# A change to a kernel

A Trainium2 kernel in raw Bass. Each change is traced through the code before it is run; then its result is given, and at the end why.

## The inputs

From the reference program:

~~~python
kernel_name = 'mk_vit_tower_d1_tok_img1024_r4_2068d8'
~~~

The reference program's inputs, by name, type and shape:

~~~text
x: float32 [64, 256, 64, 2]
L0_tok_log_dt: float32 [256]
L0_tok_inv_A_real: float32 [256, 64]
L0_tok_A_imag: float32 [256, 64]
L0_tok_B_ri: float32 [256, 64, 2]
L0_attn_Wq: float32 [256, 256]
L0_attn_bq: float32 [256]
L0_attn_Wk: float32 [256, 256]
L0_attn_bk: float32 [256]
L0_attn_Wv: float32 [256, 256]
L0_attn_bv: float32 [256]
L0_attn_Wo: float32 [256, 256]
L0_attn_bo: float32 [256]
L0_ffn_router_w: float32 [8, 256]
L0_ffn_w1: float32 [8, 256, 1024]
L0_ffn_w2: float32 [8, 1024, 256]
~~~

## The kernel

This version passes the check below. Parts that the changes do not touch are left out, as marked.

~~~python
import numpy as np
import concourse.bass as bass
from concourse import mybir
from contextlib import ExitStack
FP32 = mybir.dt.float32
BF16 = mybir.dt.bfloat16
U32 = mybir.dt.uint32
ALU = mybir.AluOpType
ACT = mybir.ActivationFunctionType
AX = mybir.AxisListType
B, T, H = 64, 256, 256
NS = 64
NH, HS = 16, 16
HD = HS // 2
E, F, TOPK = 8, 1024, 2
N = B * T
CAP = int(1.25 * N * TOPK / E) + 1
P = 128
CAPP = (CAP + P - 1) // P * P
ROWS = E * CAPP
TAG = 65536.0
RW = 272
GATE, TAGC = H, H + E
DROP = 1.0e6
EPS = 1e-5
NEG = -3.0e38
def settle(engine, passed):
    engine.sem_inc(passed, 1)
def token_mixer(nc, h0, buf, cT, log_dt, inv_a, a_imag, b_ri):
    PAIRS = T // 2
    K0 = 32
    LV = [32, 64, 128]
    TOFF = {32: 0, 64: 32, 128: 96}
    GP, BODY = 4, 8
    ITER = PAIRS // BODY
    CREDIT = 12
    ZR = ROWS // ITER
    with ExitStack() as ctx:
        sb = lambda n, s, d=FP32: ctx.enter_context(nc.sbuf_tensor(n, s, d))
        sem = lambda n: ctx.enter_context(nc.semaphore(n))
        c_in = sb("c_in", [P, 2, GP, 2, 2 * B])
        par = sb("par", [P, 5, PAIRS])
        sc = sb("sc", [P, 8, PAIRS])
        dpow = sb("dpow", [P, 2, 8, PAIRS])
        first = sb("first", [P, PAIRS, 2, K0])
        tmp = sb("tmp", [P, 2, PAIRS, K0 // 2])
        gen = sb("gen", [P, BODY, 2, T])
        cross = sb("cross", [P, BODY, 2, 224])
        mixed = sb("mixed", [P, 4, 2, T])
        zero = sb("zero", [P, ZR * RW // P])
        ps = ctx.enter_context(nc.psum_tensor("ps_mix", [P, 4, 2, T], FP32))
        passed = sem("passed")
        par_in = sem("par_in")
        c_loaded = [sem(f"c_loaded{g}") for g in range(2)]
        chain = sem("mix_chain")
        exps = sem("mix_exps")
        zero_set = sem("zero_set")
        c_zeroed = sem("c_zeroed")
        zero_out = sem("zero_out")
        first_ready = sem("first_ready")
        base_ready = sem("base_ready")
        cross_ready = sem("cross_ready")
        gen_ready = sem("gen_ready")
        pe_done = sem("mix_pe_done")
        evac_a = sem("mix_evac_act")
        evac_v = sem("mix_evac_dve")
        stored = [sem(f"mix_stored{k}") for k in range(4)]
        block = ctx.enter_context(nc.Block())
        h0v = h0.rearrange("(c hp q) l -> hp c (q l)", c=B, hp=2)
        bufv = buf.rearrange("r w -> (r w)")
        def clear_rows(sp, i):
            sp.dma_start(bufv[bass.ds(i * ZR * RW, ZR * RW)].rearrange("(p n) -> p n", p=P), zero[:])\
              .then_inc(zero_out, 16)
        def load_c(sp, g, first_pair):
            for hp in range(2):
                sp.dma_start(c_in[NS * hp:NS * hp + NS, g, :, :, B * hp:B * hp + B],
                             cT[NS * hp:NS * hp + NS, bass.ds(first_pair, GP)]).then_inc(c_loaded[g], 16)
        def store(sp, t, first_pair):
            for hp in range(2):
                sp.dma_start(h0v[hp, :, bass.ds(first_pair * T, 2 * T)],
                             mixed[B * hp:B * hp + B, t].rearrange("c q l -> c (q l)")).then_inc(stored[t], 16)
        @block.sync
        def _(sp):
            for k, src in enumerate((log_dt, inv_a, a_imag)):
                sp.dma_start(par[:, k, :], src).then_inc(par_in, 16)
            sp.dma_start(par[:, 3:5, :], b_ri).then_inc(par_in, 16)
            for count in (*stored, evac_a, evac_v):
                sp.sem_inc(count, 1)
            sp.wait_ge(c_zeroed, 1)
            for g in range(2):
                load_c(sp, g, g * GP)
            sp.wait_ge(zero_set, 1)
            with sp.Fori(0, ITER - 1) as i:
                for t in range(4):
                    if t % 2 == 0:
                        sp.wait_ge(evac_a, 2 * i + t // 2 + 2)
                    else:
                        sp.wait_ge(evac_v, 2 * i + t // 2 + 2)
                    settle(sp, passed)
                    store(sp, t, i * BODY + 2 * t)
                    if t % 2 == 1:
                        g = t // 2
                        sp.wait_ge(pe_done, 4 * i + 2 * g + 2)
                        settle(sp, passed)
                        load_c(sp, g, (i + 1) * BODY + g * GP)
                clear_rows(sp, i)
            i = ITER - 1
            clear_rows(sp, i)
            for t in range(4):
                sp.wait_ge(evac_a if t % 2 == 0 else evac_v, 2 * i + t // 2 + 2)
                store(sp, t, i * BODY + 2 * t)
            for t in range(4):
                sp.wait_ge(stored[t], 32 * ITER + 1)
            sp.wait_ge(zero_out, 16 * ITER)
        @block.gpsimd
        def _(pool):
            nc.gpsimd.memset(c_in[:], 0.0).then_inc(c_zeroed, 1)
            nc.gpsimd.memset(zero[:], 0.0).then_inc(zero_set, 1)
            pool.wait_ge(first_ready, 1)
            def base(i, g):
                for q in range(g * GP, (g + 1) * GP):
                    nc.gpsimd.tensor_copy(gen[:, q, :, 0:K0], first[:, bass.ds(i * BODY + q, 1)]
                                          .rearrange("p o r l -> p (o r) l")).then_inc(base_ready, 1)
            for g in range(2):
                base(0, g)
            with pool.Fori(0, ITER - 1) as i:
                for g in range(2):
                    pool.wait_ge(pe_done, 4 * i + 2 * g + 2)
                    settle(pool, passed)
                    base(i + 1, g)
        @block.scalar
        def _(act):
            act.wait_ge(par_in, 64)
            nc.scalar.activation(sc[:, 0, :], par[:, 0, :], ACT.Exp).then_inc(exps, 1)
            nc.scalar.activation(sc[:, 1, :], par[:, 1, :], ACT.Exp).then_inc(exps, 1)
            act.wait_ge(first_ready, 1)
            def crosses(i, g):
                for j, k in enumerate(LV):
                    for q in range(g * GP, (g + 1) * GP):
                        if j == 0:
                            act.wait_ge(gen_ready, i * 24 + g * 12)
                            src = first[:, bass.ds(i * BODY + q, 1)].rearrange("p o r l -> p (o r) l")
                        else:
                            act.wait_ge(gen_ready, i * 24 + CREDIT + g * 12 + (j - 1) * 4 + q % GP + 1)
                            src = gen[:, q, :, 0:k]
                        nc.scalar.activation(cross[:, q, :, TOFF[k]:TOFF[k] + k], src, ACT.Copy,
                                             scale=dpow[:, 1, 5 + j, bass.ds(i * BODY + q, 1)])\
                            .then_inc(cross_ready, 1)
            def copy_out(i, t):
                act.wait_ge(pe_done, 4 * i + t + 1)
                act.wait_ge(stored[t], 32 * i + 1)
                nc.scalar.activation(mixed[:, t], ps[:, t],
                                     ACT.Copy).then_inc(evac_a, 1)
            crosses(0, 0)
            crosses(0, 1)
            copy_out(0, 0)
            with act.Fori(1, ITER) as i:
                crosses(i, 0)
                copy_out(i - 1, 2)
                crosses(i, 1)
                copy_out(i, 0)
            copy_out(ITER - 1, 2)
        @block.vector
        def _(dve):
            steps = [0]
            def link(ins):
                steps[0] += 1
                ins.then_inc(chain, 1)
                dve.wait_ge(chain, steps[0])
# ... lines 170 to 209 left out
            def doublings(i, g):
                for j, k in enumerate(LV):
                    for q in range(g * GP, (g + 1) * GP):
                        if j == 0:
                            dve.wait_ge(base_ready, i * BODY + q + 1)
                        dve.wait_ge(cross_ready, i * 24 + g * 12 + j * 4 + q % GP + 1)
                        dr = dpow[:, 0, 5 + j, bass.ds(i * BODY + q, 1)]
                        c = cross[:, q, :, TOFF[k]:TOFF[k] + k]
                        v.scalar_tensor_tensor(gen[:, q, 0, k:2 * k], gen[:, q, 0, 0:k], dr, c[:, 1],
                                               ALU.mult, ALU.add)
                        v.scalar_tensor_tensor(gen[:, q, 1, k:2 * k], gen[:, q, 1, 0:k], dr, c[:, 0],
                                               ALU.mult, ALU.subtract).then_inc(gen_ready, 1)
            def copy_out(i, t):
                dve.wait_ge(pe_done, 4 * i + t + 1)
                dve.wait_ge(stored[t], 32 * i + 1)
                v.tensor_copy(mixed[:, t], ps[:, t])\
                    .then_inc(evac_v, 1)
# ... lines 227 to 236 left out
        def _(pe):
            with pe.Fori(0, ITER) as i:
                for t in range(4):
                    g = t // 2
                    if t % 2 == 0:
                        pe.wait_ge(c_loaded[g], 32 * (i + 1))
                        pe.wait_ge(evac_a, 2 * i + t // 2 + 1)
                    else:
                        pe.wait_ge(evac_v, 2 * i + t // 2 + 1)
                    pe.wait_ge(gen_ready, 24 * i + CREDIT + g * 12 + 8 + (2 * t + 1) % 4 + 1)
                    for pp in range(2):
                        q = 2 * t + pp
                        for ri in range(2):
                            last = nc.tensor.matmul(ps[:, t, pp, :], c_in[:, g, q % GP, ri, :],
                                                    gen[:, q, ri, :], start=(ri == 0), stop=(ri == 1))
                    last.then_inc(pe_done, 1)
def attention_and_routing(nc, h0, buf, out, parts, w_qk, w_v, w_o, router, b_qk, b_v, b_o, rope,
                          masks, idents, ones, consts):
    SLABS = NH // 2
    KS = 6 * HD
    KM = KS + 3
    J = T // P
    with ExitStack() as ctx:
        sb = lambda n, s, d=FP32: ctx.enter_context(nc.sbuf_tensor(n, s, d))
        sem = lambda n: ctx.enter_context(nc.semaphore(n))
        sem2 = lambda n: [ctx.enter_context(nc.semaphore(f"{n}{p}")) for p in range(2)]
# ... lines 263 to 284 left out
        xT = sb("xT", [P, 2, T])
# ... lines 286 to 321 left out
        psm = ctx.enter_context(nc.psum_tensor("psm", [P, 2, 512], FP32))
        pse = ctx.enter_context(nc.psum_tensor("pse", [P, 2, 2, 512], FP32))
        psa = ctx.enter_context(nc.psum_tensor("psa", [P, 512], FP32))
        psb = ctx.enter_context(nc.psum_tensor("psb", [P, 512], FP32))
        passed = sem("passed")
# ... lines 327 to 334 left out
        xT_ready = sem("xT_ready")
# ... lines 336 to 377 left out
        block = ctx.enter_context(nc.Block())
        def pipeline(engine, step):
            for b in range(-3, 4):
                step(0, b)
            with engine.Fori(1, B // 4 - 1) as i:
                for p in range(4):
                    step(i, p)
            for b in range(B - 4, B + 1):
                step(0, b)
        def stages(i, p):
            if not isinstance(i, int):
                return True, True, True, True
            return 0 <= p < B, 0 <= p + 1 < B, 0 <= p + 3 < B, 0 <= p - 1 < B
        def num(i, p, k=0):
            return i * 4 + (p + k + 1)
        def pairs(i, p, k):
            return i * 2 + ((p + k) // 2 + 1)
        def first(i, p, k=0):
            return isinstance(i, int) and p + k < 0
# ... lines 397 to 412 left out
            def rows_of(dram, i, p):
                return dram[bass.ds(i * (4 * T) + p * T, T), :].rearrange("(j q) h -> q j h", j=J)
# ... lines 415 to 463 left out
        @block.scalar
        def _(act):
            act.wait_ge(w_in, 16 * 21)
            copy = lambda dst_, bank, done: nc.scalar.activation(
                dst_[:].rearrange("q a t -> q (a t)"), bank[:], ACT.Copy).then_inc(done, 1)
            def step(i, p):
                s3, s2, s1, r = stages(i, p)
                n = num(i, p)
                def exps(k):
                    act.wait_ge(e_pe, 6 * (n - 1) + k + 1)
                    if not first(i, p, -1):
                        act.wait_ge(pv_pe, 2 * (n - 1))
                    nc.scalar.activation(pt[:, k, :], pse[:, k % 2].rearrange("q a t -> q (a t)"),
                                         ACT.Exp).then_inc(e_exp, 1)
                def weighted(half):
                    act.wait_ge(pv_pe, 2 * (n - 1) + half + 1)
                    copy(ov, psb, ov_ready)
                if s3:
                    exps(0)
                    exps(1)
                if r:
                    act.wait_ge(dif_ready, num(i, p, -1))
                    nc.scalar.activation(ex[:], dif[:], ACT.Exp).then_inc(ex_ready, 1)
                if s3:
                    exps(2)
                    exps(3)
                    weighted(0)
                    exps(4)
                    exps(5)
                    weighted(1)
                if s1:
                    act.wait_ge(xT_pe, num(i, p, 3))
                    copy(xT, psa, xT_ready)
                if s3:
                    act.wait_ge(yT_pe, n)
                    copy(yT, psb, yT_ready)
                    act.wait_ge(x2T_pe, n)
                    copy(x2T, psb, x2T_ready)
            pipeline(act, step)
        @block.gpsimd
        def _(pool):
# ... lines 505 to 516 left out
            pool.wait_ge(fixed, 8)
            def rsqrt(k, var_sem, out_sem, count):
                pool.wait_ge(var_sem, count)
                g_.tensor_tensor(rstd[:, k], rstd[:, k], halfneg[:], ALU.pow).then_inc(out_sem, 1)
            def step(i, p):
# ... lines 522 to 535 left out
                if s1:
# ... lines 537 to 543 left out
                    pool.wait_ge(q_rot, n)
                    g_.tensor_tensor(qk[:, 0], rc[:, 0, 0], rc[:, 0, 1], ALU.subtract).then_inc(pool_chain, 1)
                if s3:
                    rsqrt(1, var2, rstd2, num(i, p))
                if s1:
                    pool.wait_ge(k_rot, n)
                    g_.tensor_tensor(qk[:, 1], rc[:, 1, 0], rc[:, 1, 1], ALU.subtract).then_inc(pool_chain, 1)
                    pool.wait_ge(pool_chain, c + 2)
                    if not first(i, p, 2):
                        pool.wait_ge(parts_out, 16 * (n - 1))
                    g_.tensor_tensor(split[:, 0], qk[:], zeros[:], ALU.add).then_inc(pool_chain, 1)
                    pool.wait_ge(pool_chain, c + 3)
                    g_.tensor_tensor(rest[:], qk[:], split[:, 0], ALU.subtract).then_inc(pool_chain, 1)
                    pool.wait_ge(pool_chain, c + 4)
                    g_.tensor_tensor(split[:, 1], rest[:], zeros[:], ALU.add).then_inc(pool_chain, 1)
# ... lines 559 to 571 left out
        def _(dve):
# ... lines 573 to 575 left out
            COUNT = 64
            def step(i, p):
                s3, s2, s1, r = stages(i, p)
                used = [0]
                def link(ins):
                    used[0] += 1
                    ins.then_inc(dchain, 1)
                    dve.wait_ge(dchain, COUNT * (num(i, p) + 2) + used[0])
                def bc(ap):
                    return ap.unsqueeze(2).to_broadcast([P, J, E])
                def moments(x, k, done):
                    for j in range(J):
                        link(v.bn_stats(stats[:, k, j], x[:, j]))
                    for j in range(J):
                        settle(dve, passed)
                        link(v.bn_aggr(mv[:, k, j], stats[:, k, j]))
                    v.tensor_scalar(rstd[:, k], mv[:, k, :, 1], EPS, None, ALU.add).then_inc(done, 1)
                def normalise(dst_, x, k, done):
                    for j in range(J):
                        last = v.tensor_scalar(dst_[:, j], x[:, j], mv[:, k, j, 0:1], rstd[:, k, j:j + 1],
                                               ALU.subtract, ALU.mult)
                    last.then_inc(done, 1)
                n3, m = num(i, p, 3), (p + 3) % 2
                n, q = num(i, p, -1), (p - 1) % 2
                def choose():
# ... lines 601 to 610 left out
                    v.tensor_tensor(chosen[:], oh[:, 0], oh[:, 1], ALU.add).then_inc(chosen_ready, 1)
                    v.tensor_tensor(dif[:], top[:, 1], top[:, 0], ALU.subtract).then_inc(dif_ready, 1)
                def place():
                    dve.wait_ge(rank_pe, n)
# ... lines 615 to 632 left out
                    link(v.tensor_copy(xa[:, q, :, TAGC], tagc[:]))
                    v.tensor_scalar(tagc[:], tagc[:], -float(T), None, ALU.add).then_inc(slot_ready, 1)
                def divide(half):
                    dve.wait_ge(ovT_pe, 2 * (num(i, p) - 1) + half + 1)
                    ot = psa[:].rearrange("q (c h w) -> q c h w", c=4, h=4)
                    link(v.reciprocal(rsum[:, half], ot[:, :, :, HS]))
                    for a in range(2):
                        yy = y[:, :, half * P + a * 64:half * P + a * 64 + 64]\
                            .rearrange("q j (h w) -> q j h w", h=4)
                        last = v.tensor_tensor(yy, ot[:, a * J:(a + 1) * J, :, 0:HS],
                                               rsum[:, half, a * J:(a + 1) * J].unsqueeze(3)
                                               .to_broadcast([P, J, 4, HS]), ALU.mult)
                    last.then_inc(y_ready, 1)
                def maxima(k):
                    dve.wait_ge(m_pe, 12 * num(i, p) + k + 1)
                    j, g, s0, ns = fills[k]
                    v.tensor_reduce(nmax[:, j, g, s0:s0 + ns],
                                    psm[:, k % 2].rearrange("q (s t) -> q s t", s=ns),
                                    AX.X, ALU.max, negate=True).then_inc(m_red, 1)
                def rotate(x, pe_done, done):
                    dve.wait_ge(pe_done, n3)
                    if not first(i, p, 2):
                        dve.wait_ge(pool_chain, 5 * (n3 - 1))
                    for half in range(2):
                        last = v.scalar_tensor_tensor(rc[:, x, half], psa[:, half * T:(half + 1) * T],
                                                      bqk[:, 2 * x + half:2 * x + half + 1],
                                                      rot[:, x, half], ALU.add, ALU.mult)
                    last.then_inc(done, 1)
                def some(ks):
                    if s2:
                        for k in ks:
                            maxima(k)
# ... lines 665 to 686 left out
                if s2:
# ... lines 688 to 693 left out
                    link(v.tensor_copy(msplit[:, 1], mrest[:]))
                    v.tensor_tensor(msplit[:, 2], mrest[:], msplit[:, 1], ALU.subtract).then_inc(nT_ready, 1)
                if s1:
                    rotate(0, q_pe, q_rot)
# ... lines 698 to 727 left out
        def _(pe):
# ... lines 729 to 731 left out
            def transposes(dst_, src, done):
                for kc in range(2):
                    for j in range(J):
                        last = nc.tensor.transpose(dst_[:, (kc * J + j) * P:(kc * J + j + 1) * P],
                                                   src[:, j, kc * P:(kc + 1) * P], ident[:])
                last.then_inc(done, 1)
            def step(i, p):
                s3, s2, s1, r = stages(i, p)
                n = num(i, p)
                def scores_t(k):
# ... lines 742 to 755 left out
                    for g in range(2):
                        last = mm(pse[:, k % 2, g].rearrange("q (s t) -> q s t", s=ns)[:, :, 0:P], identb[:],
                                  mask[:, 1, 0:ns], start=False, stop=True)
                    last.then_inc(e_pe, 1)
                def weigh(half, a):
                    pe.wait_ge(e_exp, 6 * (n - 1) + 3 * half + 2 + a)
                    p1 = pt[:, 3 * half].rearrange("q (g s t) -> q g s t", g=2, s=4)
                    p0 = pt[:, 3 * half + 1 + a].rearrange("q (g s t) -> q g s t", g=2, s=2)
# ... lines 764 to 774 left out
                    if a == 1:
                        last.then_inc(pv_pe, 1)
                def turn_sums(half):
                    pe.wait_ge(ov_ready, 2 * (n - 1) + half + 1)
                    for a in range(2):
                        for j in range(J):
                            c = a * J + j
                            last = nc.tensor.transpose(psa[:, c * P:(c + 1) * P], ov[:, a, j * P:(j + 1) * P],
                                                       ident[:])
                    last.then_inc(ovT_pe, 1)
                def scores(k):
                    if k == 0:
# ... lines 787 to 796 left out
                    mm(psm[:, k % 2].rearrange("q (s t) -> q s t", s=ns)[:, :, w - P:w], identb[:],
                       mask[:, 0, 0:ns], start=False, stop=True).then_inc(m_pe, 1)
                def some(ks):
                    if s2:
                        for k in ks:
                            scores(k)
                def project(x, done):
                    for half in range(2):
                        for kc in range(2):
                            last = mm(psa[:, half * T:(half + 1) * T],
                                      wqk[:, kc, (2 * x + half) * P:(2 * x + half + 1) * P], xT[:, kc],
                                      start=(kc == 0), stop=(kc == 1))
                    last.then_inc(done, 1)
                def by_token(dst_, xt, w, done):
                    width = w.shape[2]
                    for j in range(J):
                        for kc in range(2):
                            last = mm(dst_[:, j * width:(j + 1) * width], xt[:, kc, j * P:(j + 1) * P],
                                      w[:, kc], start=(kc == 0), stop=(kc == 1))
                    last.then_inc(done, 1)
                def counts():
                    pe.wait_ge(chosen_ready, num(i, p, -1))
                    if isinstance(i, int) and p + 2 >= B:
                        pe.wait_ge(v_ready, B)
                    else:
                        pe.wait_ge(v_ready, num(i, p, 2))
                    mm(psa[:, 0:E], tri[:], chosen[:, 0], start=True, stop=True)
                    mm(psa[:, E:2 * E], tri[:], chosen[:, 1], start=True, stop=False)
                    mm(psa[:, E:2 * E], allone[:], chosen[:, 0], start=False, stop=True)
                    mm(psa[:, 2 * E:3 * E], allone[:], chosen[:, 0], start=True, stop=False)
                    mm(psa[:, 2 * E:3 * E], allone[:], chosen[:, 1], start=False, stop=True)\
                        .then_inc(rank_pe, 1)
                if s3:
# ... lines 830 to 835 left out
                if s3:
                    if not first(i, p, -1):
                        pe.wait_ge(lg_ready, num(i, p, -1))
                    weigh(0, 0)
# ... lines 840 to 856 left out
                some((8, 9))
                if s3:
                    pe.wait_ge(y_ready, 2 * (n - 1) + 1)
                    turn_sums(1)
                some((10, 11))
                if s3:
                    pe.wait_ge(y_ready, 2 * n)
                    transposes(psb, y, yT_pe)
                if s1:
                    pe.wait_ge(xn_ready, num(i, p, 3))
                    if not s3 and not first(i, p, 2):
                        pe.wait_ge(v_ready, num(i, p, 2))
                    transposes(psa, xn, xT_pe)
                if s2:
                    if s3:
                        pe.wait_ge(yT_ready, n)
                    pe.wait_ge(m_red, 12 * num(i, p, 1))
                    nc.tensor.transpose(psb[0:J * NH, 0:P], nmax[:].rearrange("q j g s -> q (j g s)"),
                                        ident[:]).then_inc(nT_pe, 1)
                if s1:
                    pe.wait_ge(xT_ready, num(i, p, 3))
                    project(0, q_pe)
                if s3:
                    pe.wait_ge(yT_ready, n)
                    if s2:
                        pe.wait_ge(nT_ready, num(i, p, 1))
                    by_token(psb, yT, wo, o_pe)
                if s1:
                    pe.wait_ge(q_rot, num(i, p, 3))
                    project(1, k_pe)
                    pe.wait_ge(k_rot, num(i, p, 3))
                    by_token(psa, xT, wv, v_pe)
                if s3:
                    pe.wait_ge(x2_ready, n)
                    transposes(psb, xa[:, p % 2], x2T_pe)
                    pe.wait_ge(x2T_ready, n)
                    by_token(psb, x2T, wr, lg_pe)
            pipeline(pe, step)
def expert_mlps(nc, buf, out, w1, w2, identity):
    C = 4
    FULL = CAPP // (C * P)
    assert CAPP == FULL * C * P + P and FULL % 2 == 0
    PER = FULL + 1
    FB, KC = F // P, H // P
    HB = 4
    with ExitStack() as ctx:
        sb = lambda n, s, d=FP32: ctx.enter_context(nc.sbuf_tensor(n, s, d))
        sem = lambda n: ctx.enter_context(nc.semaphore(n))
        sem2 = lambda n: [ctx.enter_context(nc.semaphore(f"{n}{p}")) for p in range(2)]
        wa = sb("wa", [P, 2, KC, F])
        wb = sb("wb", [P, 2, FB, H])
        ident = sb("ident_f", [P, P])
        identb = sb("ident_b", [P, P], BF16)
        x = sb("x", [P, 2, C, RW])
        xT = sb("xT_f", [P, KC, C * P])
        hT = sb("hT", [P, 2, FB, C * P])
        ys = sb("ys", [P, 2, C, H])
        tok = sb("tok", [P, 2, C], U32)
        ps_t = ctx.enter_context(nc.psum_tensor("ps_t", [P, KC, C * P], FP32))
        ps_h = ctx.enter_context(nc.psum_tensor("ps_h", [P, HB, C * P], FP32))
        ps_y = ctx.enter_context(nc.psum_tensor("ps_y", [P, 2, 2, H], FP32))
        passed = sem("passed")
        ident_in = sem("ident_in")
        ident_ready = sem("ident_ready")
        rows_in = sem2("rows_in")
        weights_in = sem2("weights_in")
        rows_free = sem("rows_free")
        t_pe = sem("t_pe")
        xT_ready = sem("x_turned")
        h_pe = sem("h_pe")
        silu_done = sem("silu_done")
        y_pe = sem("y_pe")
        y_scaled = sem("y_scaled")
        added = sem2("added")
        adds_done = sem("adds_done")
        block = ctx.enter_context(nc.Block())
        def experts(engine, chunk):
            def pair(i, final):
                for p in range(2):
                    with engine.Fori(0, FULL // 2) as j:
                        for u in range(2):
                            chunk(i, p, j, u, C, False)
                    chunk(i, p, FULL // 2, 0, 1, final and p == 1)
            with engine.Fori(0, E // 2 - 1) as i:
                pair(i, False)
            pair(E // 2 - 1, True)
        def number(i, p, j, u):
            return i * (2 * PER) + (p * PER + u) + j * 2
        def uses(i, p, j, u):
            return i * PER + j + (PER * p + u) // 2
        def half_of(p, u):
            return (p + u) % 2
        @block.sync
        def _(sp):
            sp.dma_start(identb[:], identity).then_inc(ident_in, 16)
            sp.dma_start(wa[:, 0], w1[0].rearrange("(k q) f -> q k f", k=KC)).then_inc(weights_in[0], 16)
            sp.dma_start(wb[:, 0], w2[0].rearrange("(k q) f -> q k f", k=FB)).then_inc(weights_in[0], 16)
            def chunk(i, p, j, u, tiles, last):
                b = half_of(p, u)
                sp.wait_ge(rows_free, number(i, p, j, u) + 1)
                settle(sp, passed)
                row = i * (2 * CAPP) + j * (2 * C * P) + (p * CAPP + u * C * P)
                sp.dma_start(x[:, b, 0:tiles], buf[bass.ds(row, tiles * P), :]
                             .rearrange("(t q) w -> q t w", q=P)).then_inc(rows_in[b], 16)
            experts(sp, chunk)
        @block.gpsimd
        def _(pool):
            pool.wait_ge(ident_in, 16)
            nc.gpsimd.tensor_copy(ident[:], identb[:]).then_inc(ident_ready, 1)
            def chunk(i, p, j, u, tiles, last):
                b = half_of(p, u)
                c = number(i, p, j, u)
                pool.wait_ge(y_scaled, 2 * c + 2 + 2)
                settle(pool, passed)
                for t in range(tiles):
                    nc.gpsimd.indirect_dma_start(
                        out, bass.IndirectOffsetOnAxis(tok[:, b, t:t + 1], 0), ys[:, b, t, :], None,
                        bounds_check=N - 1, oob_is_err=False, compute_op=ALU.add)\
                        .then_inc(added[b], 16 if tiles == C else 64)
                pool.wait_ge(added[b], (uses(i, p, j, u) + 1) * 64)
                pool.sem_inc(adds_done, 1)
            experts(pool, chunk)
        @block.scalar
        def _(act):
            act.sem_inc(silu_done, HB)
            def chunk(i, p, j, u, tiles, last):
                b = half_of(p, u)
                c = number(i, p, j, u)
                w = tiles * P
                for fb in range(FB):
                    act.wait_ge(h_pe, 8 * c + fb + 1)
                    nc.scalar.activation(hT[:, b, fb, 0:w], ps_h[:, fb % HB, 0:w], ACT.Silu)\
                        .then_inc(silu_done, 1)
                if tiles == 1 and not last:
                    e1 = i * 2 + (p + 1)
                    act.dma_start(wa[:, 1 - p], w1[bass.ds(e1, 1)].rearrange("o (k q) f -> q (o k) f", k=KC))\
                       .then_inc(weights_in[1 - p], 16)
                    act.dma_start(wb[:, 1 - p], w2[bass.ds(e1, 1)].rearrange("o (k q) f -> q (o k) f", k=FB))\
                       .then_inc(weights_in[1 - p], 16)
            experts(act, chunk)
        @block.vector
        def _(dve):
            v = nc.vector
            dve.sem_inc(rows_free, 2)
            dve.sem_inc(adds_done, 2)
            dve.sem_inc(y_scaled, 2)
            def turned(n):
                dve.wait_ge(t_pe, n)
                v.tensor_copy(xT[:], ps_t[:]).then_inc(xT_ready, 1)
            turned(1)
            def chunk(i, p, j, u, tiles, last):
                b = half_of(p, u)
                c = number(i, p, j, u)
                if not last:
                    turned(c + 2)
                dve.wait_ge(adds_done, c + 1)
                v.tensor_scalar(tok[:, b, 0:tiles], x[:, b, 0:tiles, TAGC], -1.0, TAG, ALU.mult, ALU.add)
                for half in range(2):
                    ts = [t for t in (2 * half, 2 * half + 1) if t < tiles]
                    if ts:
                        dve.wait_ge(y_pe, 2 * c + half + 1)
                    for t in ts:
                        last_ = v.tensor_scalar(ys[:, b, t, :], ps_y[:, half, t % 2],
                                                x[:, b, t, bass.ds(i * 2 + (GATE + p), 1)], None, ALU.mult)
                    if half == 0 or tiles == C:
                        last_.then_inc(y_scaled, 1 if tiles == C else 2)
                dve.wait_ge(y_scaled, 2 * c + 2 + 2)
                dve.sem_inc(rows_free, 1)
            experts(dve, chunk)
        @block.tensor
        def _(pe):
            mm = nc.tensor.matmul
            pe.wait_ge(ident_ready, 1)
            def turn(b):
                for kc in range(KC):
                    for t in range(C):
                        last = nc.tensor.transpose(ps_t[:, kc, t * P:(t + 1) * P],
                                                   x[:, b, t, kc * P:(kc + 1) * P], ident[:])
                last.then_inc(t_pe, 1)
            pe.wait_ge(rows_in[0], 16)
            turn(0)
            def chunk(i, p, j, u, tiles, last):
                b = half_of(p, u)
                c = number(i, p, j, u)
                w = tiles * P
                if u == 0:
                    pe.wait_ge(weights_in[p], 32 * (i + 1))
                pe.wait_ge(xT_ready, c + 1)
                for fb in range(FB):
                    pe.wait_ge(silu_done, 8 * c + fb + 1)
                    for kc in range(KC):
                        hmm = mm(ps_h[:, fb % HB, 0:w], wa[:, p, kc, fb * P:(fb + 1) * P], xT[:, kc, 0:w],
                                 start=(kc == 0), stop=(kc == KC - 1))
                    hmm.then_inc(h_pe, 1)
                if not last:
                    pe.wait_ge(rows_in[1 - b], 16 * (uses(i, p, j, u) + 1 if b == 0 else uses(i, p, j, u) + 2))
                    turn(1 - b)
                pe.wait_ge(silu_done, 8 * c + 8 + HB)
                for t in range(tiles):
                    if t % 2 == 0:
                        pe.wait_ge(y_scaled, 2 * c + t // 2 + 1)
                    for fb in range(FB):
                        ymm = mm(ps_y[:, t // 2, t % 2], hT[:, b, fb, t * P:(t + 1) * P], wb[:, p, fb],
                                 start=(fb == 0), stop=(fb == FB - 1))
                    if t % 2 == 1:
                        ymm.then_inc(y_pe, 1)
                if tiles == 1:
                    ymm.then_inc(y_pe, 2)
            experts(pe, chunk)
def mixer_inputs(i):
    def state(a):
        return np.ascontiguousarray(a.reshape(2, T // 2, NS).transpose(0, 2, 1).reshape(P, T // 2))
    x = i["x"].reshape(B, 2, T // 2, NS, 2)
    cT = np.ascontiguousarray(x.transpose(1, 3, 2, 4, 0).reshape(P, T // 2, 2, B))
    ld = state(np.broadcast_to(i["L0_tok_log_dt"][:, None], (T, NS)))
    b = i["L0_tok_B_ri"].reshape(2, T // 2, NS, 2).transpose(0, 2, 3, 1).reshape(P, 2, T // 2)
    return {"cT": cT, "log_dt": ld, "inv_a": state(i["L0_tok_inv_A_real"]),
            "a_imag": state(i["L0_tok_A_imag"]), "b_ri": np.ascontiguousarray(b)}
def attention_inputs(i):
    f = np.arange(P)
    g, d, s = f // 64, f // 8 % 8, f % 8
    even = (2 * s + g) * HS + 2 * d
    cols = (even, even + 1)
    T2 = lambda w: np.ascontiguousarray(w.T.reshape(2, P, -1).transpose(1, 0, 2))
    w_qk = np.concatenate([i[f"L0_attn_W{x}"][c] for x in "qk" for c in cols], 0)
    b_qk = np.stack([i[f"L0_attn_b{x}"][c] for x in "qk" for c in cols], 1)
    theta = np.float32(1.0 / 10000.0) ** (np.float32(2.0) * np.arange(HD, dtype=np.float32) / np.float32(HS))
    ang = (np.arange(1, T + 1, dtype=np.float32)[:, None] * theta).astype(np.float32)
    cs = np.stack([np.cos(ang).T[d], np.sin(ang).T[d]], 1).astype(np.float32)
    rope = np.stack([cs * np.float32(HS ** -0.5), cs], 1)
    q = np.arange(P)
    later = np.where(q[None, :] > q[:, None], NEG, 0.0)
    masks = np.stack([np.broadcast_to(m[:, None, :], (P, 4, P)) for m in (later, later.T)], 1)
    idents = np.stack([np.eye(P), (q[:, None] < q[None, :]), np.ones((P, P))], 1)
    e = np.arange(E, dtype=np.float32)
    consts = np.stack([np.broadcast_to(x, (T // P, E)) for x in (E - e, e * CAPP)], 0)
    bf = lambda a: np.ascontiguousarray(a.astype(mybir.dt.np(BF16)))
    return {"w_qk": T2(w_qk), "w_v": T2(i["L0_attn_Wv"]), "w_o": T2(i["L0_attn_Wo"]),
            "router": T2(i["L0_ffn_router_w"]), "b_qk": np.ascontiguousarray(b_qk),
            "b_v": i["L0_attn_bv"], "b_o": i["L0_attn_bo"], "rope": rope, "masks": bf(masks),
            "idents": bf(idents), "ones": bf(np.ones((3, (NH // 2) * T))),
            "consts": np.ascontiguousarray(np.broadcast_to(consts, (P, 2, T // P, E)).astype(np.float32))}
def kernel(**inputs):
    import concourse.bacc as _bacc
    from concourse.bass_utils import run_bass_kernel_spmd as _run
    i = {name: np.asarray(a) for name, a in inputs.items()}
    nc = _bacc.Bacc("TRN2", target_bir_lowering=False, num_devices=1)
    arrays = {}
    def given(found):
        aps = []
        for name, a in found.items():
            arrays[f"in_{name}"] = np.ascontiguousarray(a)
            aps.append(nc.dram_tensor(f"in_{name}", a.shape, mybir.dt.from_np(a.dtype),
                                      kind="ExternalInput").ap())
        return aps
    mixer, attn = given(mixer_inputs(i)), given(attention_inputs(i))
    identity = attn[9][:, 0, :]
    w1, w2 = given({"w1": i["L0_ffn_w1"], "w2": i["L0_ffn_w2"]})
    h0 = nc.dram_tensor("h0", (N, H), FP32, kind="Internal").ap()
    buf = nc.dram_tensor("expert_rows", (ROWS, RW), FP32, kind="Internal").ap()
    parts = nc.dram_tensor("split_parts", (2, 6, P, T), BF16, kind="Internal").ap()
    out = nc.dram_tensor("out_rows", (N, H), FP32, kind="ExternalOutput").ap()
    token_mixer(nc, h0, buf, *mixer)
    attention_and_routing(nc, h0, buf, out, parts, *attn)
    expert_mlps(nc, buf, out, w1, w2, identity)
    r = _run(nc, [arrays], core_ids=[0])
    return r.results[0]["out_rows"].reshape(B, T, H)
~~~

## The check

Each version is built for the chip and then run in the instruction-level simulator with its race detector on. The run must end, and the outputs must be finite and agree with the reference within bounds. A version can fail by a data race, a semaphore race, a deadlock, NaN or inf, wrong values, a read of memory that it has not written, or a refusal by the build. The simulator fills memory that was never written with NaN and refuses most reads of bytes that still belong to an earlier tile. The race detector takes semaphore waits and drains, with what follows from them, as order. Queue order serves between TensorE's matmuls and transposes, except in the row-tile case below; on another engine it does not order a compute instruction's write after an earlier compute instruction's read, whatever the distance. It also counts as data races, when nothing orders them, two engines on one PSUM bank and 32-partition quadrant, reads included; two matmuls from different row tiles of one tiling mode into one bank and quadrant; and two Pool instructions in which different Q7 cores both read or both write the same 16 partitions, the cores being counted from each operand's start partition. A wait on an engine's compute instruction covers its earlier compute instructions. Most reads of SBUF or PSUM bytes last written under another tensor's name are refused, padding included.

## Change 1, to the kernel above

~~~diff
--- before.py
+++ after.py
@@ -4,6 +4,7 @@
 from contextlib import ExitStack
 FP32 = mybir.dt.float32
 BF16 = mybir.dt.bfloat16
+FP32R = mybir.dt.float32r
 U32 = mybir.dt.uint32
 ALU = mybir.AluOpType
 ACT = mybir.ActivationFunctionType
@@ -26,6 +27,10 @@
 NEG = -3.0e38
 def settle(engine, passed):
     engine.sem_inc(passed, 1)
+def high(engine, out, x):
+    return engine.tensor_copy(out, x)
+def low(engine, out, x, high_part):
+    return engine.tensor_tensor(out, x, high_part.bitcast(FP32), ALU.subtract)
 def token_mixer(nc, h0, buf, cT, log_dt, inv_a, a_imag, b_ri):
     PAIRS = T // 2
     K0 = 32
@@ -899,17 +904,21 @@
     PER = FULL + 1
     FB, KC = F // P, H // P
     HB = 4
+    PRODUCTS = ((0, 0), (0, 1), (1, 0))
     with ExitStack() as ctx:
         sb = lambda n, s, d=FP32: ctx.enter_context(nc.sbuf_tensor(n, s, d))
         sem = lambda n: ctx.enter_context(nc.semaphore(n))
         sem2 = lambda n: [ctx.enter_context(nc.semaphore(f"{n}{p}")) for p in range(2)]
-        wa = sb("wa", [P, 2, KC, F])
-        wb = sb("wb", [P, 2, FB, H])
+        wa_raw = sb("wa_raw", [P, KC, F])
+        wb_raw = sb("wb_raw", [P, FB, H])
+        wa = sb("wa", [P, 2, 2, KC, F], FP32R)
+        wb = sb("wb", [P, 2, 2, FB, H], FP32R)
         ident = sb("ident_f", [P, P])
         identb = sb("ident_b", [P, P], BF16)
         x = sb("x", [P, 2, C, RW])
-        xT = sb("xT_f", [P, KC, C * P])
-        hT = sb("hT", [P, 2, FB, C * P])
+        xT = sb("xT_f", [P, 2, KC, C * P], FP32R)
+        hT = sb("hT", [P, 2, 2, FB, C * P], FP32R)
+        h_raw = sb("h_raw", [P, HB, C * P])
         ys = sb("ys", [P, 2, C, H])
         tok = sb("tok", [P, 2, C], U32)
         ps_t = ctx.enter_context(nc.psum_tensor("ps_t", [P, KC, C * P], FP32))
@@ -920,6 +929,11 @@
         ident_ready = sem("ident_ready")
         rows_in = sem2("rows_in")
         weights_in = sem2("weights_in")
+        w_high = sem("w_high")
+        w_ready = sem("w_ready")
+        x_high = sem("x_high")
+        h_high = sem("h_high")
+        h_ready = sem("h_ready")
         rows_free = sem("rows_free")
         t_pe = sem("t_pe")
         xT_ready = sem("x_turned")
@@ -930,10 +944,19 @@
         added = sem2("added")
         adds_done = sem("adds_done")
         block = ctx.enter_context(nc.Block())
-        def experts(engine, chunk):
+        def experts(engine, chunk, begin=None, middle=None):
             def pair(i, final):
                 for p in range(2):
-                    with engine.Fori(0, FULL // 2) as j:
+                    more = not (final and p == 1)
+                    if begin and more:
+                        begin(i, p)
+                    half = FULL // 4 if middle and more else 0
+                    if half:
+                        with engine.Fori(0, half) as j:
+                            for u in range(2):
+                                chunk(i, p, j, u, C, False)
+                        middle(i, p)
+                    with engine.Fori(half, FULL // 2) as j:
                         for u in range(2):
                             chunk(i, p, j, u, C, False)
                     chunk(i, p, FULL // 2, 0, 1, final and p == 1)
@@ -949,8 +972,8 @@
         @block.sync
         def _(sp):
             sp.dma_start(identb[:], identity).then_inc(ident_in, 16)
-            sp.dma_start(wa[:, 0], w1[0].rearrange("(k q) f -> q k f", k=KC)).then_inc(weights_in[0], 16)
-            sp.dma_start(wb[:, 0], w2[0].rearrange("(k q) f -> q k f", k=FB)).then_inc(weights_in[0], 16)
+            sp.dma_start(wa_raw[:], w1[0].rearrange("(k q) f -> q k f", k=KC)).then_inc(weights_in[0], 16)
+            sp.dma_start(wb_raw[:], w2[0].rearrange("(k q) f -> q k f", k=FB)).then_inc(weights_in[0], 16)
             def chunk(i, p, j, u, tiles, last):
                 b = half_of(p, u)
                 sp.wait_ge(rows_free, number(i, p, j, u) + 1)
@@ -963,6 +986,14 @@
         def _(pool):
             pool.wait_ge(ident_in, 16)
             nc.gpsimd.tensor_copy(ident[:], identb[:]).then_inc(ident_ready, 1)
+            def low_weights(q, count):
+                pool.wait_ge(w_high, count)
+                settle(pool, passed)
+                low(nc.gpsimd, wa[:, q, 1], wa_raw[:], wa[:, q, 0]).then_inc(w_ready, 1)
+                low(nc.gpsimd, wb[:, q, 1], wb_raw[:], wb[:, q, 0]).then_inc(w_ready, 1)
+            low_weights(0, 2)
+            def middle(i, p):
+                low_weights(1 - p, 4 * i + (2 * p + 4))
             def chunk(i, p, j, u, tiles, last):
                 b = half_of(p, u)
                 c = number(i, p, j, u)
@@ -975,25 +1006,27 @@
                         .then_inc(added[b], 16 if tiles == C else 64)
                 pool.wait_ge(added[b], (uses(i, p, j, u) + 1) * 64)
                 pool.sem_inc(adds_done, 1)
-            experts(pool, chunk)
+            experts(pool, chunk, middle=middle)
         @block.scalar
         def _(act):
             act.sem_inc(silu_done, HB)
             def chunk(i, p, j, u, tiles, last):
                 b = half_of(p, u)
                 c = number(i, p, j, u)
-                w = tiles * P
+                w = C * P if tiles == C else 2 * P
                 for fb in range(FB):
                     act.wait_ge(h_pe, 8 * c + fb + 1)
-                    nc.scalar.activation(hT[:, b, fb, 0:w], ps_h[:, fb % HB, 0:w], ACT.Silu)\
+                    act.wait_ge(h_ready, 8 * c + fb + 1)
+                    nc.scalar.activation(h_raw[:, fb % HB, 0:w], ps_h[:, fb % HB, 0:w], ACT.Silu)\
                         .then_inc(silu_done, 1)
-                if tiles == 1 and not last:
-                    e1 = i * 2 + (p + 1)
-                    act.dma_start(wa[:, 1 - p], w1[bass.ds(e1, 1)].rearrange("o (k q) f -> q (o k) f", k=KC))\
-                       .then_inc(weights_in[1 - p], 16)
-                    act.dma_start(wb[:, 1 - p], w2[bass.ds(e1, 1)].rearrange("o (k q) f -> q (o k) f", k=FB))\
-                       .then_inc(weights_in[1 - p], 16)
-            experts(act, chunk)
+            def begin(i, p):
+                act.wait_ge(h_pe, 8 * number(i, p, 0, 0) + 1)
+                e1 = i * 2 + (p + 1)
+                act.dma_start(wa_raw[:], w1[bass.ds(e1, 1)].rearrange("o (k q) f -> q (o k) f", k=KC))\
+                   .then_inc(weights_in[1 - p], 16)
+                act.dma_start(wb_raw[:], w2[bass.ds(e1, 1)].rearrange("o (k q) f -> q (o k) f", k=FB))\
+                   .then_inc(weights_in[1 - p], 16)
+            experts(act, chunk, begin)
         @block.vector
         def _(dve):
             v = nc.vector
@@ -1002,11 +1035,29 @@
             dve.sem_inc(y_scaled, 2)
             def turned(n):
                 dve.wait_ge(t_pe, n)
-                v.tensor_copy(xT[:], ps_t[:]).then_inc(xT_ready, 1)
+                high(v, xT[:, 0], ps_t[:]).then_inc(x_high, 1)
+                dve.wait_ge(x_high, n)
+                low(v, xT[:, 1], ps_t[:], xT[:, 0]).then_inc(xT_ready, 1)
+            def high_weights(q):
+                high(v, wa[:, q, 0], wa_raw[:]).then_inc(w_high, 1)
+                high(v, wb[:, q, 0], wb_raw[:]).then_inc(w_high, 1)
+            def middle(i, p):
+                dve.wait_ge(weights_in[1 - p], 32 * (i + (1 + p)))
+                high_weights(1 - p)
+            dve.sem_inc(h_ready, HB)
+            dve.wait_ge(weights_in[0], 32)
+            high_weights(0)
             turned(1)
             def chunk(i, p, j, u, tiles, last):
                 b = half_of(p, u)
                 c = number(i, p, j, u)
+                w = C * P if tiles == C else 2 * P
+                for fb in range(FB):
+                    dve.wait_ge(silu_done, 8 * c + fb + 1 + HB)
+                    high(v, hT[:, b, 0, fb, 0:w], h_raw[:, fb % HB, 0:w]).then_inc(h_high, 1)
+                    dve.wait_ge(h_high, 8 * c + fb + 1)
+                    low(v, hT[:, b, 1, fb, 0:w], h_raw[:, fb % HB, 0:w], hT[:, b, 0, fb, 0:w])\
+                        .then_inc(h_ready, 1)
                 if not last:
                     turned(c + 2)
                 dve.wait_ge(adds_done, c + 1)
@@ -1022,7 +1073,7 @@
                         last_.then_inc(y_scaled, 1 if tiles == C else 2)
                 dve.wait_ge(y_scaled, 2 * c + 2 + 2)
                 dve.sem_inc(rows_free, 1)
-            experts(dve, chunk)
+            experts(dve, chunk, middle=middle)
         @block.tensor
         def _(pe):
             mm = nc.tensor.matmul
@@ -1038,26 +1089,31 @@
             def chunk(i, p, j, u, tiles, last):
                 b = half_of(p, u)
                 c = number(i, p, j, u)
-                w = tiles * P
+                w = C * P if tiles == C else 2 * P
                 if u == 0:
-                    pe.wait_ge(weights_in[p], 32 * (i + 1))
+                    pe.wait_ge(w_ready, 4 * i + (2 * p + 2))
                 pe.wait_ge(xT_ready, c + 1)
                 for fb in range(FB):
                     pe.wait_ge(silu_done, 8 * c + fb + 1)
                     for kc in range(KC):
-                        hmm = mm(ps_h[:, fb % HB, 0:w], wa[:, p, kc, fb * P:(fb + 1) * P], xT[:, kc, 0:w],
-                                 start=(kc == 0), stop=(kc == KC - 1))
+                        for k, (a, o) in enumerate(PRODUCTS):
+                            hmm = mm(ps_h[:, fb % HB, 0:w], wa[:, p, a, kc, fb * P:(fb + 1) * P],
+                                     xT[:, o, kc, 0:w], start=(kc == k == 0),
+                                     stop=(kc == KC - 1 and k == 2))
                     hmm.then_inc(h_pe, 1)
                 if not last:
                     pe.wait_ge(rows_in[1 - b], 16 * (uses(i, p, j, u) + 1 if b == 0 else uses(i, p, j, u) + 2))
                     turn(1 - b)
-                pe.wait_ge(silu_done, 8 * c + 8 + HB)
                 for t in range(tiles):
                     if t % 2 == 0:
                         pe.wait_ge(y_scaled, 2 * c + t // 2 + 1)
                     for fb in range(FB):
-                        ymm = mm(ps_y[:, t // 2, t % 2], hT[:, b, fb, t * P:(t + 1) * P], wb[:, p, fb],
-                                 start=(fb == 0), stop=(fb == FB - 1))
+                        if t == 0:
+                            pe.wait_ge(h_ready, 8 * c + fb + 1 + HB)
+                        for k, (a, o) in enumerate(PRODUCTS):
+                            ymm = mm(ps_y[:, t // 2, t % 2], hT[:, b, a, fb, t * P:(t + 1) * P],
+                                     wb[:, p, o, fb], start=(fb == k == 0),
+                                     stop=(fb == FB - 1 and k == 2))
                     if t % 2 == 1:
                         ymm.then_inc(y_pe, 1)
                 if tiles == 1:
~~~

### Trace

1. Diff hunk by hunk.
- Adds `FP32R` and the helpers `high` (a copy into an output) and `low` (`x` minus `high_part.bitcast(FP32)`).
- In `expert_mlps`, `PRODUCTS` holds three pairs. New buffers are `wa_raw`, `wb_raw` and `h_raw`. `wa`, `wb`, `xT` and `hT` gain a part axis and become FP32R.
- New semaphores: `w_high`, `w_ready`, `x_high`, `h_high`, `h_ready`.
- `experts` gains `begin` and `middle`, and the loop is split at `half`.
- SP loads expert 0 into the raw buffers.
- Pool adds `low_weights`, at the start and in `middle`.
- ACT writes `h_raw`, waits on `h_ready`, and issues the next weight load in `begin`. Tail width becomes 256.
- DVE splits xT in `turned`, splits weights, and splits h per `fb`.
- PE waits on `w_ready`, issues three matmuls per product, and its `silu_done` wait before the second product becomes `h_ready`.

2. Constants. CAP = 5121 and CAPP = 5248, so FULL = 10 and PER = 11. `FULL // 4` = 2, so engines with `middle` run j = 0..1, then `middle`, then j = 2..4. The others run j = 0..4. `number` and `uses` take j itself, so chunk numbers agree on every engine: 0..3, middle, 4..9, tail 10.

3. Space per partition: raw weights 16384, wa and wb 65536, idents 768, x 8704, xT 8192, hT 65536, h_raw 8192, ys 8192, tok 32. The sum is 181536 bytes, against about 212992 usable. PSUM is unchanged: `ps_t` 2 banks, `ps_h` 4, `ps_y` 2. It fits.

4. Does `w_high` count right? Expert 0 gives 2. `middle(i, p)` is number 2i+p+1, so its total is 4i+2p+4, which is what Pool waits for. PE for expert 2i+p waits for `4 * i + (2 * p + 2)`: expert 0 wants 2, expert 1 wants 4, expert 7 wants 16. There are eight pairs of lows, 16 in all. The counts meet.

5. Does `weights_in` count right? `middle(0,0)` waits for 32 on `weights_in[1]`, its first load. `middle(0,1)` waits for 64 on `weights_in[0]`: SP's 32 plus ACT's 32. `middle(3,0)` waits for 128 on side 1, its fourth load. Both loads of a pair must finish for the full value, and no later load on that semaphore is in flight, since the next `begin` uses the other side. ACT's first use of side 0 comes after PE has begun expert 1, hence after DVE's wait for 32. No foreign increment can fill the count.

6. Can `begin` overwrite `wa_raw` while it is being read? It waits for `h_pe` at `8 * number(i, p, 0, 0) + 1`. That matmul follows PE's `w_ready` wait on the lows of expert 2i+p. Those lows follow `w_high`, hence the DVE copies too. All readers of the raw bytes have completed. Indices `e1` run 1..7, within w1.

7. Can `middle` overwrite `wa[:, 1-p]` while PE reads it? Those bytes belong to the preceding expert. DVE has passed `y_pe` waits of chunks 0..3 of the present expert, and TensorE matmuls complete in program order by the Trainium skill's TensorE page, so the preceding expert's are done. Pool's old reads of `wa[:, q, 0]` are covered by `w_ready` to PE to `y_pe`. Pool's new write follows `w_high`.

8. The h ring, first chunk. ACT fb = 0..3 meets `h_ready` 1..4 from the initial 4. At fb = 4 it needs 5, which is the low of fb 0, the last reader of slot 0. DVE waits for `silu_done` at 8c+fb+5, which is exactly that activation given the initial 4. It then issues high, waits `h_high` 8c+fb+1, and issues low. The high read is complete before low increments `h_ready`, so ACT's overwrite is ordered. Chunk 1 continues at 9, and the tail too adds eight. `h_ready` is raised by DVE alone, and the initial increment precedes the lows.

9. Is `hT[:, b]` free when DVE rewrites it in chunk c? Its readers are PE's second products of c-2, and DVE waited for `y_pe` of c-2. For the tail c-2 = 10 the increment of 2 follows the last matmul. DVE's own earlier low read of part 0 is ordered through `h_ready`, PE and `y_pe`. The removed `silu_done` wait is replaced by `h_ready` at 8c+fb+5 for each fb at t = 0. Tiles 1..3 inherit it in PE queue order.

10. xT. `turned(1)` waits t_pe 1, high, x_high 1, low, `xT_ready` 1. `turned(c+2)` rewrites xT after PE's turn, which follows PE's first products of chunk c. PE rewrites `ps_t` only after `xT_ready` c+1, and both DVE reads precede that. The second operand of low is SBUF, so there is only one PSUM input. DVE's earlier read of `xT[:, 0]` is ordered through `xT_ready`, PE and `t_pe`.

11. Could the new DVE order deadlock? DVE chunk c does eight splits, then `turned(c+2)`. The splits need ACT, which needs PE's first products, which need `xT_ready` c+1 from the previous chunk's DVE work. PE's turn needs `rows_in[1-b]`, whose SP load needs `rows_free` c+2: initial 2 plus DVE chunks 0..c-1, already complete. PE's second products need only the present splits and `y_scaled` 2c+1 and, at t = 2, 2c+2, both from chunk c-1. No cycle.

12. `middle` and the adds. At chunk 4 DVE needs adds of chunks up to 2; at chunk 5 it needs chunk 3, and only at chunk 6 chunk 4, beyond Pool's `middle`. DVE raised `w_high` before its chunk 4, so Pool gets through. DVE's `middle` needs ACT's `begin`, whose `h_pe` target comes in the expert's first chunk. The chunk figures: adds_done starts at 2 and the wait is c+1, so chunk c needs Pool chunks through c-2; chunk 5 needs 3 and chunk 6 needs 4. The conclusion stands.

13. Tail width 256. `turn` always transposes C tiles, and x's other tiles hold rows of earlier full loads, written and finite. PE writes 256 columns of `ps_h`, ACT reads 256, DVE writes 256 of `hT`, and PE reads 128. Nothing is unwritten, and rows past 128 never reach an output.

14. Banks and flags. `start=(kc == k == 0)` is true only for the first of six matmuls; `start=(fb == k == 0)` only for the first of 24. Two `ps_y` groups per bank run one after another, never both open. PE reuses a `ps_h` bank only after `silu_done` 8c+fb+1, the activation four back. DVE no longer meets ACT on any bank, as it reads `h_raw`.

15. Operands. Both matmul operands are FP32R, produced by instructions with FP32R outputs; outputs are fp32 and at most one bank. The transposes keep fp32 x and `ident`. Pool touches SBUF only. Whether Pool `tensor_tensor` may write FP32R, and how it rounds, the Trainium skill does not say; this is a residual risk.

16. Values. The three products drop only low times low. If the copy rounds to FP32R, the remainder restores most precision; routing is decided earlier and untouched. PRODUCTS pairs `(0,1)` and `(1,0)` index weights and xT, then hT and wb, consistently.

17. Weighing. No count disagreement, race or cycle was found. The riskiest new access is the reload of `wa_raw` in `begin`, closed by `act.wait_ge(h_pe, 8 * number(i, p, 0, 0) + 1)` together with PE's `w_ready` wait. The remaining doubt is a builder rule or rounding detail of FP32R. The forecast is a pass.

Verdict before the run: it passes the check (chance of passing: 84 in 100).

### Result

The version passed the check.

## Why change 1 passed

A near version was refused by the build:

~~~text
AssertionError: tensor_scalar on nc.gpsimd: op0=bitwise_and and op1=bypass must each be one of bypass, add, subtract, mult, max, min, is_equal, is_gt, is_ge, is_le, is_lt, the Pool engine's TENSOR_SCALAR op set (neuron-cc: NCC_IXCG966 "Instruction engine check failed (Pool)"; a bit-vector op pair is a Vector-engine-only form there, NCC_IBIR766). not_equal and the bit-vector ops run on nc.vector.tensor_scalar; divide, pow, mod and abs_max on neither engine's tensor_scalar
  line 975, in expert_mlps: @block.gpsimd
  line 987, in _: split_weights(0, 2)
  line 980, in split_weights: high(nc.gpsimd, wa[:, q, 0], wa[:, q, 1]).then_inc(w_high, 1)
[cut]
~~~

From that version to this one (the hunks that bear on the fault; 9 others are left out):

~~~diff
--- before.py
+++ after.py
@@ -29,7 +29,7 @@
     engine.sem_inc(passed, 1)
 def high(engine, out, x):
-    return engine.tensor_scalar(out.bitcast(U32), x.bitcast(U32), 0xFFFFF000, None, ALU.bitwise_and)
+    return engine.tensor_copy(out, x)
 def low(engine, out, x, high_part):
-    return engine.tensor_tensor(out, x, high_part, ALU.subtract)
+    return engine.tensor_tensor(out, x, high_part.bitcast(FP32), ALU.subtract)
 def token_mixer(nc, h0, buf, cT, log_dt, inv_a, a_imag, b_ri):
     PAIRS = T // 2
@@ -977,17 +987,12 @@
             pool.wait_ge(ident_in, 16)
             nc.gpsimd.tensor_copy(ident[:], identb[:]).then_inc(ident_ready, 1)
-            def split_weights(q, count):
-                high(nc.gpsimd, wa[:, q, 0], wa[:, q, 1]).then_inc(w_high, 1)
-                high(nc.gpsimd, wb[:, q, 0], wb[:, q, 1]).then_inc(w_high, 1)
+            def low_weights(q, count):
                 pool.wait_ge(w_high, count)
                 settle(pool, passed)
-                low(nc.gpsimd, wa[:, q, 1], wa[:, q, 1], wa[:, q, 0]).then_inc(w_ready, 1)
-                low(nc.gpsimd, wb[:, q, 1], wb[:, q, 1], wb[:, q, 0]).then_inc(w_ready, 1)
-            pool.wait_ge(weights_in[0], 32)
-            split_weights(0, 2)
-            def begin(i, p):
-                pool.wait_ge(weights_in[1 - p], 32 * (i + (1 + p)))
-                settle(pool, passed)
-                split_weights(1 - p, 4 * i + (2 * p + 4))
+                low(nc.gpsimd, wa[:, q, 1], wa_raw[:], wa[:, q, 0]).then_inc(w_ready, 1)
+                low(nc.gpsimd, wb[:, q, 1], wb_raw[:], wb[:, q, 0]).then_inc(w_ready, 1)
+            low_weights(0, 2)
+            def middle(i, p):
+                low_weights(1 - p, 4 * i + (2 * p + 4))
             def chunk(i, p, j, u, tiles, last):
                 b = half_of(p, u)
@@ -1033,4 +1039,13 @@
                 dve.wait_ge(x_high, n)
                 low(v, xT[:, 1], ps_t[:], xT[:, 0]).then_inc(xT_ready, 1)
+            def high_weights(q):
+                high(v, wa[:, q, 0], wa_raw[:]).then_inc(w_high, 1)
+                high(v, wb[:, q, 0], wb_raw[:]).then_inc(w_high, 1)
+            def middle(i, p):
+                dve.wait_ge(weights_in[1 - p], 32 * (i + (1 + p)))
+                high_weights(1 - p)
+            dve.sem_inc(h_ready, HB)
+            dve.wait_ge(weights_in[0], 32)
+            high_weights(0)
             turned(1)
             def chunk(i, p, j, u, tiles, last):
~~~

The easiest break was the split of the weights between engines. The near version ran `high(nc.gpsimd, wa[:, q, 0], wa[:, q, 1])`, whose body was `engine.tensor_scalar(out.bitcast(U32), x.bitcast(U32), 0xFFFFF000, None, ALU.bitwise_and)`. The message refuses that on Pool: its `tensor_scalar` op set has no bit-vector op. That rule comes from the message, not from a skill page.

Here `high` is `engine.tensor_copy(out, x)`, and the weight call sits on DVE in `high_weights`. Pool keeps only `low`, a `tensor_tensor` with `ALU.subtract`, so the refused form no longer occurs on any engine.

Moving the work added a handoff, and it holds. DVE waits `weights_in[1 - p]` at `32 * (i + (1 + p))` and raises `w_high` twice per expert. Pool waits for `4 * i + (2 * p + 4)`: 2 + 2(2i + p + 1), exactly the total. PE waits `w_ready` at `4 * i + (2 * p + 2)`. The single raw buffer is refilled only after `act.wait_ge(h_pe, 8 * number(i, p, 0, 0) + 1)`, a matmul that lies behind both lows of the present expert.

The trace in hindsight. The forecast was right. Steps 4 to 8 decided it: `w_high`, `w_ready`, `weights_in`, the raw reload and the h ring all recount correctly. The space sum of 181536 bytes also recounts.

Step 14 is false in "DVE no longer meets ACT on any bank": in the earlier kernel's `expert_mlps` DVE read only `ps_t` and `ps_y`, and ACT only `ps_h`, so they never met.

Step 15 left open whether Pool `tensor_tensor` may write FP32R, and step 16 the precision left by the copy. The pass settles the first for this builder and the second for this check's bounds; the chip was not run. Step 15 never tested the ops against Pool's op set, the near version's fault. No step rested on left-out lines.

To carry over. When a helper that takes the engine as a parameter is called on Pool, check its exact instruction and ALU op against what Pool accepts; when the work is then moved to another engine, recount the new handoff semaphore for the first and last expert.
